# A change to a kernel

A Trainium2 kernel in raw Bass. Each change is traced through the code before it is run; then its result is given, and at the end why.

## The inputs

The reference program's inputs, by name, type and shape:

~~~text
x: float32 [4, 512, 512]
ctx_2048: float32 [4, 64, 512]
mask_BxS2_ik0: int32 [4, 64]
L0_xattn_Wq: float32 [512, 512]
L0_xattn_bq: float32 [512]
L0_xattn_Wk: float32 [512, 512]
L0_xattn_bk: float32 [512]
L0_xattn_Wv: float32 [512, 512]
L0_xattn_bv: float32 [512]
L0_xattn_Wo: float32 [512, 512]
L0_xattn_bo: float32 [512]
L0_xattn_ln_gamma: float32 [512]
L0_xattn_ln_beta: float32 [512]
L0_xattn_residual_scale: float32 []
L0_ffn_router_w: float32 [8, 512]
L0_ffn_down_w: float32 [8, 16, 512]
L0_ffn_up_w: float32 [8, 512, 16]
~~~

## The kernel

This version passes the check below. Parts that the changes do not touch are left out, as marked.

~~~python
from contextlib import ExitStack
import numpy as np
import concourse.bass as bass
from concourse import mybir
ALU = mybir.AluOpType
ACT = mybir.ActivationFunctionType
AX = mybir.AxisListType
F32 = mybir.dt.float32
F32R = mybir.dt.float32r
I32 = mybir.dt.int32
U8 = mybir.dt.uint8
P = 128
NH = 16
E = 8
EPS = 1e-5
RES_SCALE_MAX = 0.3
CLIP = 50.0
LIM = 10000.0
FLT_MAX = float(np.finfo(np.float32).max)
FLT_MIN = float(np.finfo(np.float32).tiny)
R_STEP = ["S0", "S1", "S2", "S3", "q2", "q3", "S4", "S5", "S6", "S7", "Q0", "W0", "W1", "Q1", "U0", "U1", "U2", "U3",
          "W2", "W3"]
R_FIRST = ["S0", "S1", "S2", "S3", "q2", "q3", "V0", "V1", "S4", "S5", "S6", "S7", "Q0", "W0", "W1", "Q1", "W2", "W3"]
R_LAST = ["S0", "S1", "S2", "S3", "q2", "q3", "S4", "S5", "S6", "S7", "W0", "W1", "U0", "W2", "U1", "W3", "U2", "U3", "U0+", "U1+", "U2+", "U3+"]
R_BEFORE = ["K0", "K1", "K2", "K3", "Q0", "Q1"]
T_STEP = ["n0", "n1", "h0", "h1", "h2", "h3", "n2", "n3", "c0", "c1", "a0", "c2", "c3", "a1"]
T_LAST = ["n0", "n1", "n2", "n3", "c0", "c1", "a0", "c2", "c3", "a1", "n0+", "n1+", "n2+", "n3+", "a0+", "a1+"]
V_LAST = ["f0", "v00", "f1", "v01", "v10", "v11", "v20", "f2", "f3", "v21", "v30", "v31", "f0+", "f1+", "f2+", "f3+"]
V_STEP = ["f0", "f1", "v00", "v01", "v10", "v11", "v20", "v21", "f2", "f3", "v30", "v31"]
CHUNK = ["Q0", "Q1", "q2", "q3"]
BEFORE, AFTER = -1, 4
def steps_of(order, first, last):
    parts = {b: list(order) for b in range(AFTER)}
    parts[0] = [u for u in order if u[0] not in first]
    parts[AFTER - 1] = last
    return parts
class Ring:
    def __init__(self, banks, parts, apart=""):
        self.banks = banks
        self.apart = apart
        self.all = [(part + u.count("+"), u.strip("+")) for part in sorted(parts) for u in parts[part]]
    def kind(self, use):
        return use[0] if use[0] in self.apart else ""
    def bank(self, part, use):
        return self.all.index((part, use)) % self.banks
    def count(self, part, use):
        return sum(self.kind(u) == self.kind(use) for _, u in self.all[:self.all.index((part, use)) + 1])
    def freed(self, part, use):
        at = self.all.index((part, use)) - self.banks
        return None if at < 0 else (self.kind(self.all[at][1]), self.count(*self.all[at]))
def build(nc, x, ctx_t, mask_t, wq_t, bq, wk_t, bk, wv_t, bv, wo_t, bo, gamma, beta, rs, router_t, down_t, up_t, out):
    B, S, H = x.shape
    T = ctx_t.shape[1] // B
    HD = H // NH
    EI = up_t.shape[0]
    EXP_I = EI // E
    KC = H // P
    NT = S // P
    NP = NH // 2
    VW = 2 * HD + 2
    FW = EI + E
    SCALE = 1.0 / float(np.sqrt(HD))
    EXP_HI = float(np.exp(np.float64(CLIP)))
    EXP_LO = float(np.exp(np.float64(-CLIP)))
    ONE = 1.0 + 1e-8
    assert T * 2 == P and H % P == 0 and S == NT * P and HD == 32 and NT == 4 and EI == P
    ring_r = Ring(4, {BEFORE: R_BEFORE, 0: R_FIRST, 1: R_STEP, 2: R_STEP, 3: R_LAST}, apart="SU")
    ring_t = Ring(2, {BEFORE: ["h0", "h1", "h2", "h3"], **steps_of(T_STEP, "na", T_LAST)})
    ring_v = Ring(2, {**steps_of(V_STEP, "f", V_LAST)})
    assert B == AFTER
    stack = ExitStack()
    with stack:
        def sb(name, shape, dt=F32):
            return stack.enter_context(nc.sbuf_tensor(name, shape, dt))
        def sem(name):
            return stack.enter_context(nc.semaphore(name))
        def split(name, shape):
            return sb(name + "_hi", shape, F32R), sb(name + "_lo", shape, F32R)
        xs = sb("xs", [P, B * NT, H])
        stage = sb("stage", [P, 2 * KC, H])
        wq_raw, probs = stage[:, 0:KC, :], stage[:, :, :]
        wv_raw, wo_raw = xs[:, 2 * NT:2 * NT + KC, :], xs[:, 3 * NT:3 * NT + KC, :]
        wk = sb("wk", [P, KC, H])
        att, x1n = wk, wk
        hs = sb("hs", [P, KC, H])
        cen = hs
        ctx_sb = stage[:, KC:KC + 2, :].rearrange("p a n -> p (a n)").rearrange("p (k n) -> p k n", k=KC)
        wq_hi, wq_lo = split("wq", [P, KC, H])
        wo_hi, wo_lo = split("wo", [P, KC, H])
        dr_raw = sb("dr_raw", [P, KC, FW])
# ... lines 91 to 96 left out
        dr_hi, dr_lo = dr_hl[:, :, 0, :], dr_hl[:, :, 1, :]
        up_hi, up_lo = split("up", [EI, H])
# ... lines 99 to 110 left out
        hid_lg = hidden[:, NT * EI:NT * (EI + FW)].rearrange("p (t n) -> p t n", t=NT)
# ... lines 112 to 114 left out
        bv_bc, up_raw = hidden[:, 0:H], hidden[:, H:2 * H]
# ... lines 116 to 147 left out
        n_mv = sb("n_mv", [P, NT, 2])
        n_ve = sb("n_ve", [P, NT])
        n_rstd = sb("n_rstd", [P, NT])
        n_bias = sb("n_bias", [P, NT])
        rz = sb("rz", [P, NT, 2, 4, 2])
        lmax = sb("lmax", [P, NT])
        lsub = sb("lsub", [P, NT, E])
# ... lines 155 to 161 left out
        def banks(name, n):
            return [stack.enter_context(nc.psum_tensor(f"{name}{i}", [P, 512], F32)) for i in range(n)]
        ps_r4 = stack.enter_context(nc.psum_tensor("ps_r", [P, 4 * 512], F32))
        ps_r = [ps_r4[:, 512 * k:512 * (k + 1)] for k in range(4)]
        ps_t, ps_v = banks("ps_t", 2), banks("ps_v", 2)
        x0_in, x0b_in, x1_in, x2_in, x3_in, ctx_in, wq_in, wk_in, wv_in, wo_in, ffn_in = [
            sem(n) for n in ("x0_in", "x0b_in", "x1_in", "x2_in", "x3_in", "ctx_in", "wq_in", "wk_in", "wv_in", "wo_in",
                             "ffn_in")]
# ... lines 170 to 173 left out
        s_full, v_full, v_free = sem("s_full"), sem("v_full"), sem("v_free")
# ... lines 175 to 182 left out
        wq_hi_ok, wq_lo_ok, wo_hi_ok, wo_lo_ok, ffn_hi_ok, ffn_lo_ok = [
            sem(n) for n in ("wq_hi_ok", "wq_lo_ok", "wo_hi_ok", "wo_lo_ok", "ffn_hi_ok", "ffn_lo_ok")]
# ... lines 185 to 189 left out
        rz_ok = sem("rz_ok")
        attt_hi_ok = sem("attt_hi_ok")
        xb_ok = sem("xb_ok")
        d_st_ok, d_mv_ok, d_ve_ok, d_rstd_ok, x1_ok = (
            sem("d_st_ok"), sem("d_mv_ok"), sem("d_ve_ok"), sem("d_rstd_ok"), sem("x1_ok"))
        n_st_ok, n_mv_ok, n_ve_ok, n_rstd_ok, x1n_ok, x1t_hi_ok = (
            sem("n_st_ok"), sem("n_mv_ok"), sem("n_ve_ok"), sem("n_rstd_ok"), sem("x1n_ok"), sem("x1t_hi_ok"))
        tanh_ok, cross_ok, lmax_ok, lsub_ok, lexp_ok = (
            sem("tanh_ok"), sem("cross_ok"), sem("lmax_ok"), sem("lsub_ok"), sem("lexp_ok"))
        diff_ok, beats_ok, rank_ok, kept_ok, lsum_ok, lrec_ok, gate_ok, hid_ok, hidg_ok, hidt_hi_ok = [
# ... lines 200 to 202 left out
        def wide(w):
            return w.rearrange("(k p) n -> p k n", p=P)
        x_tiles = x.rearrange("b (t p) h -> p (b t) h", p=P)
        out_tiles = out.rearrange("b (t p) h -> p (b t) h", p=P)
        def rows(v, n):
            return v.rearrange("(a h) -> a h", a=1).broadcast_to([n, H])
        @block.sync
        def _(sp):
            sp.dma_start(xs[:, 0:2, :], x_tiles[:, 0:2, :]).then_inc(x0_in, 16)
            sp.dma_start(xs[:, 2:NT, :], x_tiles[:, 2:NT, :]).then_inc(x0b_in, 16)
            sp.dma_start(ctx_sb[:, :, :], wide(ctx_t)).then_inc(ctx_in, 16)
            sp.dma_start(wk[:, :, :], wide(wk_t)).then_inc(wk_in, 16)
            sp.dma_start(wq_raw[:, :, :], wide(wq_t)).then_inc(wq_in, 16)
            sp.dma_start(wv_raw[:, :, :], wide(wv_t)).then_inc(wv_in, 16)
# ... lines 217 to 229 left out
            def store(bb, done):
                for t in range(NT):
                    sp.wait_ge(done, NT * bb + t + 1 if done is out_ok else t + 1)
                    sp.dma_start(out_tiles[:, bass.ds(NT * bb + t, 1), :],
                                 xs[:, bass.ds(NT * bb + t, 1), :]).then_inc(stored, 16)
# ... lines 235 to 239 left out
        def _(pe):
            def passes(dst, pairs, start=True, stop=True):
                n = len(pairs)
                for i, (w, m) in enumerate(pairs):
                    last = pe.matmul(dst, w, m, start=start and i == 0, stop=stop and i == n - 1)
                return last
            def three(hi_w, lo_w, hi_m, lo_m):
                return [(hi_w, hi_m), (hi_w, lo_m), (lo_w, hi_m)]
            def take(part, use):
                freed = ring_r.freed(part, use)
                if freed:
                    pe.wait_ge(mm_freed[freed[0]], freed[1])
                return ring_r.bank(part, use)
            def take_one(ring, part, use, free):
                freed = ring.freed(part, use)
                if freed:
                    pe.wait_ge(free, freed[1])
                return ring.bank(part, use)
            def transposes(part, use, src):
                bank = ps_t[take_one(ring_t, part, use, t_free)]
                for c in range(len(src)):
                    mmi = pe.transpose(bank[:, c * P:(c + 1) * P], src[c], ident[:, :])
                mmi.then_inc(t_full, 1)
            def chunks(buffer, t):
                return [buffer[:, t, c * P:(c + 1) * P] for c in range(KC)]
            def hs_transpose(part, bb, t):
                pe.wait_ge(hs_ok, NT * bb + t + 1)
                transposes(part, f"h{t}", chunks(hs, t))
            def query(part, m):
                k = take(part, CHUNK[m])
                if m == 0:
                    pe.wait_ge(t_free, ring_t.count(part, "h3"))
                pairs = []
                for c in range(KC):
                    cols = slice(m * P, (m + 1) * P)
                    pairs += three(wq_hi[:, c, cols], wq_lo[:, c, cols], hst_hi[:, :, c, :], hst_lo[:, :, c, :])
                passes(ps_r[k][:, :], pairs).then_inc(mm_full, 1)
            def keys(half):
                for m in range(KC):
                    bank = ps_r[ring_r.bank(BEFORE, f"K{m}")]
                    chunks_in = (2 * half, 2 * half + 1)
                    mmi = passes(bank[:, 0:B * T],
                                 [(wk[:, c, m * P:(m + 1) * P], ctx_clean[:, c, :]) for c in chunks_in],
                                 start=half == 0, stop=half == 1)
                    if half == 1:
                        mmi.then_inc(mm_full, 1)
            def values(j):
                k = take(0, f"V{j}")
                passes(ps_r[k][:, :], [(ctx_clean[:, c, j * P:(j + 1) * P], wv_raw[:, c, :]) for c in range(KC)]
                       ).then_inc(mm_full, 1)
            def scores(b, c):
                uses = [f"S{2 * c + i}" for i in range(2)]
                out = [ps_r[take(b, use)] for use in uses]
                for which, (k_part, q_part) in enumerate(((c, q_hi), (c, q_lo), (KC + c, q_hi))):
                    for i in range(2):
                        r = slice(2 * HD * i, 2 * HD * (i + 1))
                        mmi = pe.matmul(out[i][:, :], kbd[r, k_part, :], q_part[r, c, :],
                                        start=which == 0, stop=which == 2)
                        if which == 2:
                            mmi.then_inc(s_full, 1)
            def weigh(b, t, g):
                k = take_one(ring_v, b, f"v{t}{g}", v_free)
                if t == 0:
                    pe.wait_ge(probs_ok, KC * b + 2 * g + 2)
                for i in range(4):
                    p = 4 * g + i
                    mmi = pe.matmul(ps_v[k][:, i * VW:(i + 1) * VW], probs[:, p, t * P:(t + 1) * P],
                                    vbd[:, b, p, :], start=True, stop=True)
                mmi.then_inc(v_full, 1)
            def att_transpose(b, t):
                pe.wait_ge(v_free, ring_v.count(b, f"v{t}1"))
                transposes(b, f"c{t}", chunks(att, t))
            def project(b, t):
                pe.wait_ge(t_free, ring_t.count(b, f"c{t}"))
                k = take(b, f"W{t}")
                pairs = [(ones_k[:, :], bo_hl[:, :])]
                for c in range(KC):
                    pairs += three(attt_hi[:, t, c, :], attt_lo[:, t, c, :], wo_hi[:, c, :], wo_lo[:, c, :])
                passes(ps_r[k][:, :], pairs).then_inc(mm_full, 1)
            def x1n_transpose(part, bb, t):
                pe.wait_ge(x1n_ok, NT * bb + t + 1)
                transposes(part, f"n{t}", chunks(x1n, t))
            def down(part, tiles):
                for t in tiles:
                    k = take_one(ring_v, part, f"f{t}", v_free)
                    pe.wait_ge(t_free, ring_t.count(part, f"n{t}"))
                    both, cross = ps_v[k][:, 0:2 * FW], ps_v[k][:, FW:2 * FW]
                    for c in range(KC):
                        last = c == KC - 1
                        if last:
                            pe.matmul(cross, x1t_lo[:, t, c, :], dr_hi[:, c, :], start=False, stop=False)
                        mmi = pe.matmul(both, x1t_hi[:, t, c, :], dr_hl[:, c, :, :].rearrange("p a n -> p (a n)"),
                                        start=c == 0, stop=last)
                        if not last:
                            pe.matmul(cross, x1t_lo[:, t, c, :], dr_hi[:, c, :], start=False, stop=False)
                    mmi.then_inc(v_full, 1)
            def hid_transpose(part, bb, j):
                pe.wait_ge(hidg_ok, 2 * bb + j + 1)
                transposes(part, f"a{j}", [hidg[:, 2 * j + i, :] for i in range(2)])
            def up(part, t):
                if t % 2 == 0:
                    pe.wait_ge(t_free, ring_t.count(part, f"a{t // 2}"))
                k = take(part, f"U{t}")
                passes(ps_r[k][:, :], three(hidt_hi[:, t, :], hidt_lo[:, t, :], up_hi[:, :], up_lo[:, :])
                       ).then_inc(u_full, 1)
            def step(b, experts=True):
                pe.wait_ge(kbd_ok, 4 * (b + 1))
                pe.wait_ge(mm_free, ring_r.count(b - 1, "Q0"))
                scores(b, 0)
                pe.wait_ge(mm_free, ring_r.count(b - 1, "Q1"))
                if experts:
                    x1n_transpose(b, b - 1, 0)
                    x1n_transpose(b, b - 1, 1)
                scores(b, 1)
                query(b, 2)
                query(b, 3)
# ... lines 356 to 365 left out
                hs_transpose(b, b + 1, 0)
                hs_transpose(b, b + 1, 1)
                if not experts:
                    pe.wait_ge(mm_free, ring_r.count(0, "V1"))
                weigh(b, 0, 0)
                weigh(b, 0, 1)
                hs_transpose(b, b + 1, 2)
                hs_transpose(b, b + 1, 3)
                weigh(b, 1, 0)
                weigh(b, 1, 1)
                if experts:
                    x1n_transpose(b, b - 1, 2)
                    x1n_transpose(b, b - 1, 3)
                query(b, 0)
                att_transpose(b, 0)
                att_transpose(b, 1)
# ... lines 382 to 404 left out
            def last_step(b):
                pe.wait_ge(kbd_ok, 4 * (b + 1))
                pe.wait_ge(mm_free, ring_r.count(b - 1, "Q0"))
                scores(b, 0)
                pe.wait_ge(mm_free, ring_r.count(b - 1, "Q1"))
                x1n_transpose(b, b - 1, 0)
                scores(b, 1)
                query(b, 2)
                query(b, 3)
                pe.wait_ge(mm_free, ring_r.count(b, "q2"))
                scores(b, 2)
                x1n_transpose(b, b - 1, 1)
                down(b, (0,))
                pe.wait_ge(mm_free, ring_r.count(b, "q3"))
                scores(b, 3)
                weigh(b, 0, 0)
                x1n_transpose(b, b - 1, 2)
                down(b, (1,))
                weigh(b, 0, 1)
                weigh(b, 1, 0)
                weigh(b, 1, 1)
                x1n_transpose(b, b - 1, 3)
                att_transpose(b, 0)
                weigh(b, 2, 0)
                down(b, (2,))
                down(b, (3,))
                att_transpose(b, 1)
                weigh(b, 2, 1)
                project(b, 0)
                hid_transpose(b, b - 1, 0)
                weigh(b, 3, 0)
                att_transpose(b, 2)
                weigh(b, 3, 1)
                project(b, 1)
                up(b, 0)
                att_transpose(b, 3)
                project(b, 2)
                up(b, 1)
                hid_transpose(b, b - 1, 1)
                project(b, 3)
                x1n_transpose(AFTER, b, 0)
                x1n_transpose(AFTER, b, 1)
                down(AFTER, (0,))
                up(b, 2)
                down(AFTER, (1,))
                x1n_transpose(AFTER, b, 2)
                up(b, 3)
                x1n_transpose(AFTER, b, 3)
                down(AFTER, (2,))
                hid_transpose(AFTER, b, 0)
                down(AFTER, (3,))
                up(AFTER, 0)
                up(AFTER, 1)
                hid_transpose(AFTER, b, 1)
                up(AFTER, 2)
                up(AFTER, 3)
# ... lines 461 to 481 left out
        def _(act):
            def hi(part, use, dst, done):
                act.wait_ge(t_full, ring_t.count(part, use))
                c = dst.shape[1]
                act.copy(dst, ps_t[ring_t.bank(part, use)][:, 0:c * P].rearrange("p (c n) -> p c n", c=c)
                         ).then_inc(done, 1)
            def hs_norm(bb, t):
                if bb == 0:
                    act.wait_ge(ln_rstd_ok, 3 * (t // 2) + 3)
                else:
                    act.wait_ge(ln_rstd_ok, 6 + 3 * bb)
                if bb >= 2:
                    act.wait_ge(x1_ok, NT * (bb - 2) + t + 1)
                tile = NT * bb + t
                act.activation(hs[:, t, :], xs[:, bass.ds(tile, 1), :], ACT.Identity,
                               bias=ln_bias[:, bass.ds(tile, 1)], scale=ln_rstd[:, bass.ds(tile, 1)]
                               ).then_inc(hs_ok, 1)
            def x1_norm(bb, t):
                act.wait_ge(n_rstd_ok, 2 * (NT * bb + t + 1))
                act.activation(x1n[:, t, :], xs[:, NT * bb + t, :], ACT.Identity, bias=n_bias[:, t:t + 1],
                               scale=n_rstd[:, t:t + 1]).then_inc(x1n_ok, 1)
            def query_hi(part, m):
                act.wait_ge(mm_full, ring_r.count(part, CHUNK[m]))
                act.activation(q_hi[:, m, :], ps_r[ring_r.bank(part, CHUNK[m])][:, :], ACT.Identity,
                               bias=bq_sb[:, m:m + 1]).then_inc(q_hi_ok, 1)
            def key_hi(m):
                act.wait_ge(mm_full, ring_r.count(BEFORE, f"K{m}"))
                act.activation(k_hl[:, 0, m, :], ps_r[ring_r.bank(BEFORE, f"K{m}")][:, 0:B * T], ACT.Identity,
                               bias=bk_sb[:, m:m + 1]).then_inc(k_hi_ok, 1)
            def exp_scores(b, c):
                k = ring_r.bank(b, f"S{2 * c}")
                act.wait_ge(s_full, NP * b + 2 * c + 2)
                act.activation(probs[:, 2 * c:2 * c + 2, :],
                               ps_r4[:, 512 * k:512 * (k + 2)].rearrange("p (c n) -> p c n", c=2), ACT.Exp, scale=SCALE
                               ).then_inc(exp_ok, 2)
            def hs_hi(part, t):
                hi(part, f"h{t}", hst_hi[:, t, :, :], hst_hi_ok)
            def att_hi(b, t):
                hi(b, f"c{t}", attt_hi[:, t, :, :], attt_hi_ok)
            def x1_hi(part, t):
                hi(part, f"n{t}", x1t_hi[:, t, :, :], x1t_hi_ok)
            def hid_hi(part, j):
                hi(part, f"a{j}", hidt_hi[:, 2 * j:2 * j + 2, :], hidt_hi_ok)
            def hidden_tanh(part, j):
                act.wait_ge(v_free, ring_v.count(part, f"f{2 * j + 1}"))
                act.activation(hid_tanh[:, 2 * j:2 * j + 2, :], hid[:, 2 * j:2 * j + 2, :], ACT.Tanh, scale=0.5
                               ).then_inc(tanh_ok, 1)
            def exp_logits(bb, j):
                act.wait_ge(lsub_ok, 2 * bb + j + 1)
                act.activation(lexp[:, 2 * j:2 * j + 2, :], lsub[:, 2 * j:2 * j + 2, :], ACT.Exp).then_inc(lexp_ok, 1)
            def key_blocks(bb):
                cols = bass.ts(bb, T)
                for h in range(4):
                    r = slice(HD * h, HD * (h + 1))
                    act.copy(kbd[r, :, T * (h % 2):T * (h % 2) + T],
                             k_hl[r, :, :, cols].rearrange("p a c n -> p (a c) n")).then_inc(kbd_ok, 1)
            def cross(part, tiles):
                for t in tiles:
                    act.wait_ge(v_full, ring_v.count(part, f"f{t}"))
                    act.copy(hid_lg[:, t, :], ps_v[ring_v.bank(part, f"f{t}")][:, FW:2 * FW]).then_inc(cross_ok, 1)
            def take_up(part, bb, t):
                act.wait_ge(u_full, ring_r.count(part, f"U{t}"))
                if bb:
                    act.wait_ge(out_ok, NT * (bb - 1) + t + 1)
                act.copy(up_out[:, t, :], ps_r[ring_r.bank(part, f"U{t}")][:, :]).then_inc(u_free, 1)
            def step(b, experts=True):
                exp_scores(b, 0)
# ... lines 549 to 560 left out
                query_hi(b, 3)
                if not experts:
                    act.wait_ge(ffn_in, 48)
                    act.copy(dr_hi[:, :, :], dr_raw[:, :, :]).then_inc(ffn_hi_ok, 1)
                    act.copy(up_hi[:, :], up_raw[:, :]).then_inc(ffn_hi_ok, 1)
                hs_norm(b + 1, 0)
                hs_norm(b + 1, 1)
# ... lines 568 to 577 left out
                if experts:
                    hidden_tanh(b, 0)
                    exp_logits(b - 1, 0)
                    x1_norm(b - 1, 2)
                    x1_norm(b - 1, 3)
                    x1_hi(b, 2)
                    x1_hi(b, 3)
                query_hi(b, 0)
                att_hi(b, 0)
                att_hi(b, 1)
                act.wait_ge(s_full, NP * b + NP)
                key_blocks(b + 1)
                if experts:
                    cross(b, (2, 3))
                    hid_hi(b, 0)
                    hidden_tanh(b, 1)
# ... lines 594 to 598 left out
                    hid_hi(b, 1)
                    for t in range(NT):
                        take_up(b, b - 1, t)
                x1_norm(b, 0)
                x1_norm(b, 1)
            def last_step(b):
                exp_scores(b, 0)
                x1_hi(b, 0)
                exp_scores(b, 1)
                query_hi(b, 2)
                query_hi(b, 3)
                exp_scores(b, 2)
                x1_hi(b, 1)
                cross(b, (0,))
                x1_norm(b - 1, 2)
                exp_scores(b, 3)
                x1_hi(b, 2)
                cross(b, (1,))
                x1_norm(b - 1, 3)
                hidden_tanh(b, 0)
                x1_hi(b, 3)
                att_hi(b, 0)
                cross(b, (2,))
                cross(b, (3,))
                att_hi(b, 1)
                exp_logits(b - 1, 0)
                hid_hi(b, 0)
                hidden_tanh(b, 1)
                att_hi(b, 2)
                x1_norm(b, 0)
                take_up(b, b - 1, 0)
                att_hi(b, 3)
                exp_logits(b - 1, 1)
                hid_hi(b, 1)
                x1_hi(AFTER, 0)
                x1_norm(b, 1)
                x1_hi(AFTER, 1)
                cross(AFTER, (0,))
                take_up(b, b - 1, 1)
                x1_norm(b, 2)
                cross(AFTER, (1,))
                x1_hi(AFTER, 2)
                hidden_tanh(AFTER, 0)
                exp_logits(b, 0)
                x1_norm(b, 3)
                x1_hi(AFTER, 3)
                take_up(b, b - 1, 2)
                cross(AFTER, (2,))
                take_up(b, b - 1, 3)
                hid_hi(AFTER, 0)
                cross(AFTER, (3,))
                hidden_tanh(AFTER, 1)
                exp_logits(b, 1)
                hid_hi(AFTER, 1)
            def wo_high(c):
                act.copy(wo_hi[:, c, :], wo_raw[:, c, :]).then_inc(wo_hi_ok, 1)
            act.wait_ge(rs_step, 1)
            act.activation(act_first[:, :], act_first[:, :], ACT.Exp)
            act.dma_start(bk_sb[:, :], bk).then_inc(bqk_in, 16)
            act.dma_start(bq_sb[:, :], bq).then_inc(bqk_in, 16)
            for half in range(2):
                act.dma_start(mask_sb[half * T:(half + 1) * T, :], mask_t).then_inc(mask_in, 16)
            act.dma_start(rs_raw[:, :], rs.broadcast_to([P, 1])).then_inc(rs_bo_in, 16)
            act.dma_start(bo_raw[0:1, :], rows(bo, 1)).then_inc(rs_bo_in, 16)
            act.dma_start(bo_raw[32:33, :], rows(bo, 1)).then_inc(rs_bo_in, 16)
# ... lines 664 to 687 left out
        def _(dve):
            def hold(semaphore, value):
                dve.wait_ge(semaphore, value)
                dve.nop(nofuse=True)
            def ln_stats(tiles):
                for t in tiles:
                    dve.bn_stats(ln_st[:, t, :], xs[:, t, :]).then_inc(ln_st_ok, 1)
                for t in tiles:
                    dve.wait_ge(ln_st_ok, t + 1)
                    dve.bn_aggr(ln_mv[:, t, :], ln_st[:, t, :]).then_inc(ln_mv_ok, 1)
            def lo(part, use, dst, hi_part, hi_ok, n):
                dve.wait_ge(hi_ok, n)
                c = dst.shape[1]
                src = ps_t[ring_t.bank(part, use)][:, 0:c * P].rearrange("p (c n) -> p c n", c=c)
                dve.tensor_tensor(dst, src, hi_part.bitcast(F32), ALU.subtract).then_inc(t_free, 1)
            def hs_lo(part, bb, t):
                lo(part, f"h{t}", hst_lo[:, t, :, :], hst_hi[:, t, :, :], hst_hi_ok, NT * bb + t + 1)
            def att_lo(b, t):
                lo(b, f"c{t}", attt_lo[:, t, :, :], attt_hi[:, t, :, :], attt_hi_ok, NT * b + t + 1)
            def x1_lo(part, bb, t):
                lo(part, f"n{t}", x1t_lo[:, t, :, :], x1t_hi[:, t, :, :], x1t_hi_ok, NT * bb + t + 1)
            def hid_lo(part, bb, j):
                ts = slice(2 * j, 2 * j + 2)
                lo(part, f"a{j}", hidt_lo[:, ts, :], hidt_hi[:, ts, :], hidt_hi_ok, 2 * bb + j + 1)
            def query_lo(part, bb, m):
                dve.wait_ge(q_hi_ok, KC * bb + m + 1)
                dve.scalar_tensor_tensor(q_lo[:, m, :], ps_r[ring_r.bank(part, CHUNK[m])][:, :], bq_sb[:, m:m + 1],
                                         q_hi[:, m, :].bitcast(F32), ALU.add, ALU.subtract).then_inc(mm_free, 1)
            def key_lo(m):
                dve.wait_ge(k_hi_ok, m + 1)
                dve.scalar_tensor_tensor(k_hl[:, 1, m, :], ps_r[ring_r.bank(BEFORE, f"K{m}")][:, 0:B * T],
                                         bk_sb[:, m:m + 1], k_hl[:, 0, m, :].bitcast(F32), ALU.add, ALU.subtract
                                         ).then_inc(mm_free, 1)
# ... lines 721 to 730 left out
                            dve.wait_ge(v_ok, 3 * (j + 1))
                        dve.tensor_tensor(vbd[rows_out, 2 * j + i, :, s * HD:(s + 1) * HD], src, bias, ALU.add
                                          ).then_inc(mm_free if final else v_ok, 1)
            def clip(b, c):
                ps = slice(2 * c, 2 * c + 2)
                dve.wait_ge(exp_ok, NP * b + 2 * c + 2)
                dve.tensor_scalar(probs[:, ps, :], probs[:, ps, :], EXP_LO, exp_max[:, b:b + 1], ALU.max, ALU.min
                                  ).then_inc(probs_ok, 1)
            def normalise(b, halves):
                def values_of(half):
                    return ps_v[ring_v.bank(b, f"v{half}")][:, 0:4 * VW].rearrange("p (n w) -> p n w", n=4)
                def reciprocals(half):
                    t, g = int(half[0]), int(half[1])
                    dve.wait_ge(v_full, ring_v.count(b, f"v{half}"))
                    dve.reciprocal(rz[:, t, g, :, :], values_of(half)[:, :, 2 * HD:VW]).then_inc(rz_ok, 1)
                def product(half):
                    t, g = int(half[0]), int(half[1])
                    order = [u[1:] for u in V_STEP if u[0] == "v"]
                    dve.wait_ge(rz_ok, 2 * NT * b + order.index(half) + 1)
                    dve.tensor_tensor(att[:, t, 4 * 2 * HD * g:4 * 2 * HD * (g + 1)].rearrange(
                                          "p (n s d) -> p n s d", n=4, s=2),
                                      values_of(half)[:, :, 0:2 * HD].rearrange("p n (s d) -> p n s d", s=2),
                                      rz[:, t, g, :, :].unsqueeze(3).broadcast_to([P, 4, 2, HD]), ALU.mult
                                      ).then_inc(v_free, 1)
                reciprocals(halves[0])
                for half, following in zip(halves, halves[1:]):
# ... lines 757 to 759 left out
            def centre(b, tiles):
# ... lines 761 to 768 left out
                for t in tiles:
                    dve.wait_ge(d_mv_ok, n[t])
                    dve.scalar_tensor_tensor(cen[:, t, :], bank[t][:, :], d_mv[:, t, 0:1], gamma_rs[:, :],
                                             ALU.subtract, ALU.mult).then_inc(mm_free, 1)
            def residual(bb, tiles, centred):
                n = {t: NT * bb + t + 1 for t in tiles}
                x_tile = {t: xs[:, NT * bb + t, :] for t in tiles}
                dve.wait_ge(xb_ok, NT * bb + NT)
                for t in tiles:
                    dve.wait_ge(mm_free, centred[t])
                    dve.wait_ge(d_rstd_ok, n[t])
                    dve.scalar_tensor_tensor(x_tile[t], cen[:, t, :], d_rstd[:, t:t + 1], x_tile[t], ALU.mult, ALU.add
                                             ).then_inc(x1_ok, 1)
                for t in tiles:
                    hold(x1_ok, n[t])
                    dve.bn_stats(n_st[:, t, :], x_tile[t]).then_inc(n_st_ok, 1)
                for t in tiles:
                    hold(n_st_ok, n[t])
                    dve.bn_aggr(n_mv[:, t, :], n_st[:, t, :]).then_inc(n_mv_ok, 1)
            def add_cross(part, bb, tiles):
                for t in tiles:
                    bank = ps_v[ring_v.bank(part, f"f{t}")]
                    dve.wait_ge(cross_ok, NT * bb + t + 1)
                    dve.tensor_tensor(hid_lg[:, t, :], bank[:, 0:FW], hid_lg[:, t, :], ALU.add).then_inc(v_free, 1)
            def largest(part, bb, j):
                n, ts = 2 * bb + j + 1, slice(2 * j, 2 * j + 2)
                dve.wait_ge(v_free, ring_v.count(part, f"f{2 * j + 1}"))
                dve.tensor_reduce(lmax[:, ts], lg[:, ts, :], AX.X, ALU.max).then_inc(lmax_ok, 1)
                dve.wait_ge(lmax_ok, n)
                dve.tensor_tensor(lsub[:, ts, :], lg[:, ts, :], lmax[:, ts].unsqueeze(2).broadcast_to([P, 2, E]),
                                  ALU.subtract).then_inc(lsub_ok, 1)
            def router(part, bb, j):
                add_cross(part, bb, (2 * j, 2 * j + 1))
                largest(part, bb, j)
# ... lines 803 to 831 left out
            def finish(t):
                dve.wait_ge(u_full, ring_r.count(AFTER, f"U{t}"))
                xt = xs[:, NT * (B - 1) + t, :]
                dve.tensor_tensor(xt, ps_r[ring_r.bank(AFTER, f"U{t}")][:, :], xt, ALU.add).then_inc(last_ok, 1)
            def tile_residual(b, t):
                residual(b, (t,), {t: ring_r.count(b, f"W{t}")})
            def last_residual(part):
                residual(part - 1, (2, 3), {t: ring_r.count(part - 1, f"W{t}") for t in (2, 3)})
            def step(b, experts=True):
# ... lines 841 to 859 left out
                    router(b, b - 1, 0)
                clip(b, 3)
                if not experts:
                    dve.wait_ge(gamma_in, 16)
                    dve.tensor_scalar(gamma_rs[:, :], gamma_bc[:, :], rs_sb[:, :], None, ALU.mult).then_inc(rs_step, 1)
                hs_lo(b, b + 1, 0)
                hs_lo(b, b + 1, 1)
# ... lines 867 to 964 left out
            def wq_low(c):
                dve.wait_ge(wq_hi_ok, c + 1)
                dve.tensor_tensor(wq_lo[:, c, :], wq_raw[:, c, :], wq_hi[:, c, :].bitcast(F32), ALU.subtract
                                  ).then_inc(wq_lo_ok, 1)
            def clean(half):
                cs, n = slice(2 * half, 2 * half + 2), 4 * half
                dve.tensor_scalar(ctx_finite[:, cs, :], ctx_sb[:, cs, :], 0.0, 0.0, ALU.mult, ALU.is_equal
                                  ).then_inc(ctx_part, 1)
                dve.tensor_scalar(ctx_lim[:, cs, :], ctx_sb[:, cs, :], -LIM, LIM, ALU.max, ALU.min
                                  ).then_inc(ctx_part, 1)
                dve.tensor_tensor(ctx_notnan[:, cs, :], ctx_sb[:, cs, :], ctx_sb[:, cs, :], ALU.is_equal
                                  ).then_inc(ctx_part, 1)
                dve.wait_ge(ctx_part, n + 3)
                dve.copy_predicated(ctx_clean[:, cs, :], ctx_notnan[:, cs, :], ctx_lim[:, cs, :]).then_inc(ctx_part, 1)
                dve.wait_ge(ctx_part, n + 4)
                dve.copy_predicated(ctx_clean[:, cs, :], ctx_finite[:, cs, :], ctx_sb[:, cs, :]).then_inc(ctx_ok, 1)
# ... lines 981 to 1021 left out
        def _(pool):
# ... lines 1023 to 1035 left out
            def add_beta(bb):
                for t in range(NT):
                    xt = xs[:, NT * bb + t, :]
                    pool.tensor_tensor(xt, xt, beta_bc[:, :], ALU.add).then_inc(xb_ok, 1)
            def residual_powers(bb, tiles):
                for t in tiles:
                    n = NT * bb + t + 1
                    pool.wait_ge(d_mv_ok, n)
                    pool.tensor_scalar(d_ve[:, t:t + 1], d_mv[:, t, 1:2], rs_sq[:, :], EPS, ALU.mult, ALU.add
                                       ).then_inc(d_ve_ok, 1)
                    pool.wait_ge(d_ve_ok, n)
                    pool.tensor_tensor(d_rstd[:, t:t + 1], d_ve[:, t:t + 1], minus_half[:, 0:1], ALU.pow
                                       ).then_inc(d_rstd_ok, 1)
            def x1_powers(bb, tiles):
                for t in tiles:
                    n = NT * bb + t + 1
                    pool.wait_ge(n_mv_ok, n)
                    pool.tensor_scalar(n_ve[:, t:t + 1], n_mv[:, t, 1:2], 1.0, EPS, ALU.mult, ALU.add
                                       ).then_inc(n_ve_ok, 1)
                    pool.wait_ge(n_ve_ok, n)
                    pool.tensor_tensor(n_rstd[:, t:t + 1], n_ve[:, t:t + 1], minus_half[:, 0:1], ALU.pow
                                       ).then_inc(n_rstd_ok, 1)
                    pool.wait_ge(n_rstd_ok, 2 * n - 1)
                    pool.tensor_scalar(n_bias[:, t:t + 1], n_mv[:, t, 0:1], n_rstd[:, t:t + 1], -1.0, ALU.mult, ALU.mult
                                       ).then_inc(n_rstd_ok, 1)
            def add_up(bb, t):
                pool.wait_ge(u_free, NT * bb + t + 1)
                xt = xs[:, NT * bb + t, :]
                pool.tensor_tensor(xt, up_out[:, t, :], xt, ALU.add).then_inc(out_ok, 1)
            def rivals(part, bb, j):
                ts = slice(2 * j, 2 * j + 2)
                mine = lg[:, ts, :].unsqueeze(3).broadcast_to([P, 2, E, E])
                other = lg[:, ts, :].unsqueeze(2).broadcast_to([P, 2, E, E])
                pool.wait_ge(v_free, ring_v.count(part, f"f{2 * j + 1}"))
                pool.tensor_tensor(diff[:, ts, :, :], other, mine, ALU.subtract).then_inc(diff_ok, 1)
            def step(b, experts=True):
                if experts:
                    x1_powers(b - 1, (2, 3))
# ... lines 1074 to 1093 left out
            def last_step(b):
                x1_powers(b - 1, (2,))
                x1_powers(b - 1, (3,))
                rivals(b, b - 1, 0)
                residual_powers(b, (0,))
                rivals(b, b - 1, 1)
                x1_powers(b, (0,))
                residual_powers(b, (1,))
                residual_powers(b, (2,))
                x1_powers(b, (1,))
                residual_powers(b, (3,))
                add_up(b - 1, 0)
                x1_powers(b, (2,))
                add_up(b - 1, 1)
                x1_powers(b, (3,))
                rivals(AFTER, b, 0)
                add_up(b - 1, 2)
                rivals(AFTER, b, 1)
                add_up(b - 1, 3)
            pool.memset(ctx_clean[:, :, :], 0.0).then_inc(zeroed, 1)
            pool.memset(ident[:, :], 0.0).then_inc(zeroed, 1)
            pool.memset(least[:, :, :], -FLT_MIN).then_inc(zeroed, 1)
            pool.wait_ge(zeroed, 3)
            pool.affine_select(out=ident[:, :], in_=ident[:, :], compare_op=ALU.not_equal, fill=1.0, base=0,
                               pattern=[[-1, P]], channel_multiplier=1).then_inc(ident_ok, 1)
# ... lines 1119 to 1139 left out
                pool.wait_ge(wo_hi_ok, c + 1)
                pool.tensor_tensor(wo_lo[:, c, :], wo_raw[:, c, :], wo_hi[:, c, :].bitcast(F32), ALU.subtract
                                   ).then_inc(wo_lo_ok, 1)
            pool.wait_ge(ffn_in, 48)
            pool.wait_ge(ffn_hi_ok, 1)
            pool.tensor_tensor(dr_lo[:, :, :], dr_raw[:, :, :], dr_hi[:, :, :].bitcast(F32), ALU.subtract
                               ).then_inc(ffn_lo_ok, 1)
            pool.wait_ge(ffn_hi_ok, 2)
            pool.tensor_tensor(up_lo[:, :], up_raw[:, :], up_hi[:, :].bitcast(F32), ALU.subtract
                               ).then_inc(ffn_lo_ok, 1)
            pool.wait_ge(beta_in, 16)
            pool.wait_ge(hs_ok, NT)
# ... lines 1152 to 1157 left out
def _transposed(a):
    return np.ascontiguousarray(np.swapaxes(a, -1, -2))
def kernel(x, ctx_2048, mask_BxS2_ik0, L0_xattn_Wq, L0_xattn_bq, L0_xattn_Wk, L0_xattn_bk, L0_xattn_Wv, L0_xattn_bv,
# ... lines 1161 to 1165 left out
    H = x.shape[-1]
# ... lines 1167 to 1186 left out
    args = [nc.dram_tensor(n, v.shape, mybir.dt.from_np(v.dtype), kind="ExternalInput").ap() for n, v in arrays.items()]
    args.append(nc.dram_tensor("out", x.shape, mybir.dt.float32, kind="ExternalOutput").ap())
# ... lines 1189 to 1192 left out
~~~

## The check

Each version is built for the chip and then run in the instruction-level simulator with its race detector on. The run must end, and the outputs must be finite and agree with the reference within bounds. A version can fail by a data race, a semaphore race, a deadlock, NaN or inf, wrong values, a read of memory that it has not written, or a refusal by the build. The simulator fills memory that was never written with NaN and refuses most reads of bytes that still belong to an earlier tile.

## Change 1, to the kernel above

~~~diff
--- before.py
+++ after.py
@@ -26,6 +26,7 @@
 T_STEP = ["n0", "n1", "h0", "h1", "h2", "h3", "n2", "n3", "c0", "c1", "a0", "c2", "c3", "a1"]
 T_LAST = ["n0", "n1", "n2", "n3", "c0", "c1", "a0", "c2", "c3", "a1", "n0+", "n1+", "n2+", "n3+", "a0+", "a1+"]
 V_LAST = ["f0", "v00", "f1", "v01", "v10", "v11", "v20", "f2", "f3", "v21", "v30", "v31", "f0+", "f1+", "f2+", "f3+"]
+V_FIRST = ["m0", "v00", "v01", "v10", "v11", "v20", "v21", "v30", "v31"]
 V_STEP = ["f0", "f1", "v00", "v01", "v10", "v11", "v20", "v21", "f2", "f3", "v30", "v31"]
 CHUNK = ["Q0", "Q1", "q2", "q3"]
 BEFORE, AFTER = -1, 4
@@ -66,7 +67,7 @@
     assert T * 2 == P and H % P == 0 and S == NT * P and HD == 32 and NT == 4 and EI == P
     ring_r = Ring(4, {BEFORE: R_BEFORE, 0: R_FIRST, 1: R_STEP, 2: R_STEP, 3: R_LAST}, apart="SU")
     ring_t = Ring(2, {BEFORE: ["h0", "h1", "h2", "h3"], **steps_of(T_STEP, "na", T_LAST)})
-    ring_v = Ring(2, {**steps_of(V_STEP, "f", V_LAST)})
+    ring_v = Ring(2, {**steps_of(V_STEP, "f", V_LAST), 0: V_FIRST})
     assert B == AFTER
     stack = ExitStack()
     with stack:
@@ -81,7 +82,7 @@
         wq_raw, probs = stage[:, 0:KC, :], stage[:, :, :]
         wv_raw, wo_raw = xs[:, 2 * NT:2 * NT + KC, :], xs[:, 3 * NT:3 * NT + KC, :]
         wk = sb("wk", [P, KC, H])
-        att, x1n = wk, wk
+        att = wk
         hs = sb("hs", [P, KC, H])
         cen = hs
         ctx_sb = stage[:, KC:KC + 2, :].rearrange("p a n -> p (a n)").rearrange("p (k n) -> p k n", k=KC)
@@ -148,7 +149,7 @@
         n_mv = sb("n_mv", [P, NT, 2])
         n_ve = sb("n_ve", [P, NT])
         n_rstd = sb("n_rstd", [P, NT])
-        n_bias = sb("n_bias", [P, NT])
+        average = sb("average", [P, P])
         rz = sb("rz", [P, NT, 2, 4, 2])
         lmax = sb("lmax", [P, NT])
         lsub = sb("lsub", [P, NT, E])
@@ -190,10 +191,11 @@
         rz_ok = sem("rz_ok")
         attt_hi_ok = sem("attt_hi_ok")
         xb_ok = sem("xb_ok")
+        average_ok, ffn_centred = sem("average_ok"), sem("ffn_centred")
         d_st_ok, d_mv_ok, d_ve_ok, d_rstd_ok, x1_ok = (
             sem("d_st_ok"), sem("d_mv_ok"), sem("d_ve_ok"), sem("d_rstd_ok"), sem("x1_ok"))
-        n_st_ok, n_mv_ok, n_ve_ok, n_rstd_ok, x1n_ok, x1t_hi_ok = (
-            sem("n_st_ok"), sem("n_mv_ok"), sem("n_ve_ok"), sem("n_rstd_ok"), sem("x1n_ok"), sem("x1t_hi_ok"))
+        n_st_ok, n_mv_ok, n_ve_ok, n_rstd_ok, x1t_hi_ok = (
+            sem("n_st_ok"), sem("n_mv_ok"), sem("n_ve_ok"), sem("n_rstd_ok"), sem("x1t_hi_ok"))
         tanh_ok, cross_ok, lmax_ok, lsub_ok, lexp_ok = (
             sem("tanh_ok"), sem("cross_ok"), sem("lmax_ok"), sem("lsub_ok"), sem("lexp_ok"))
         diff_ok, beats_ok, rank_ok, kept_ok, lsum_ok, lrec_ok, gate_ok, hid_ok, hidg_ok, hidt_hi_ok = [
@@ -316,9 +318,14 @@
                 for c in range(KC):
                     pairs += three(attt_hi[:, t, c, :], attt_lo[:, t, c, :], wo_hi[:, c, :], wo_lo[:, c, :])
                 passes(ps_r[k][:, :], pairs).then_inc(mm_full, 1)
-            def x1n_transpose(part, bb, t):
-                pe.wait_ge(x1n_ok, NT * bb + t + 1)
-                transposes(part, f"n{t}", chunks(x1n, t))
+            def x1_transpose(part, bb, t):
+                pe.wait_ge(x1_ok, NT * bb + t + 1)
+                transposes(part, f"n{t}", chunks(xs, NT * bb + t))
+            def expert_means():
+                k = take_one(ring_v, 0, "m0", v_free)
+                pe.wait_ge(average_ok, 1)
+                pe.wait_ge(ffn_in, 48)
+                passes(ps_v[k][:, 0:FW], [(average[:, :], dr_raw[:, c, :]) for c in range(KC)]).then_inc(v_full, 1)
             def down(part, tiles):
                 for t in tiles:
                     k = take_one(ring_v, part, f"f{t}", v_free)
@@ -348,8 +355,8 @@
                 scores(b, 0)
                 pe.wait_ge(mm_free, ring_r.count(b - 1, "Q1"))
                 if experts:
-                    x1n_transpose(b, b - 1, 0)
-                    x1n_transpose(b, b - 1, 1)
+                    x1_transpose(b, b - 1, 0)
+                    x1_transpose(b, b - 1, 1)
                 scores(b, 1)
                 query(b, 2)
                 query(b, 3)
@@ -366,6 +373,7 @@
                 hs_transpose(b, b + 1, 0)
                 hs_transpose(b, b + 1, 1)
                 if not experts:
+                    expert_means()
                     pe.wait_ge(mm_free, ring_r.count(0, "V1"))
                 weigh(b, 0, 0)
                 weigh(b, 0, 1)
@@ -374,8 +382,8 @@
                 weigh(b, 1, 0)
                 weigh(b, 1, 1)
                 if experts:
-                    x1n_transpose(b, b - 1, 2)
-                    x1n_transpose(b, b - 1, 3)
+                    x1_transpose(b, b - 1, 2)
+                    x1_transpose(b, b - 1, 3)
                 query(b, 0)
                 att_transpose(b, 0)
                 att_transpose(b, 1)
@@ -407,23 +415,23 @@
                 pe.wait_ge(mm_free, ring_r.count(b - 1, "Q0"))
                 scores(b, 0)
                 pe.wait_ge(mm_free, ring_r.count(b - 1, "Q1"))
-                x1n_transpose(b, b - 1, 0)
+                x1_transpose(b, b - 1, 0)
                 scores(b, 1)
                 query(b, 2)
                 query(b, 3)
                 pe.wait_ge(mm_free, ring_r.count(b, "q2"))
                 scores(b, 2)
-                x1n_transpose(b, b - 1, 1)
+                x1_transpose(b, b - 1, 1)
                 down(b, (0,))
                 pe.wait_ge(mm_free, ring_r.count(b, "q3"))
                 scores(b, 3)
                 weigh(b, 0, 0)
-                x1n_transpose(b, b - 1, 2)
+                x1_transpose(b, b - 1, 2)
                 down(b, (1,))
                 weigh(b, 0, 1)
                 weigh(b, 1, 0)
                 weigh(b, 1, 1)
-                x1n_transpose(b, b - 1, 3)
+                x1_transpose(b, b - 1, 3)
                 att_transpose(b, 0)
                 weigh(b, 2, 0)
                 down(b, (2,))
@@ -442,14 +450,14 @@
                 up(b, 1)
                 hid_transpose(b, b - 1, 1)
                 project(b, 3)
-                x1n_transpose(AFTER, b, 0)
-                x1n_transpose(AFTER, b, 1)
+                x1_transpose(AFTER, b, 0)
+                x1_transpose(AFTER, b, 1)
                 down(AFTER, (0,))
                 up(b, 2)
                 down(AFTER, (1,))
-                x1n_transpose(AFTER, b, 2)
+                x1_transpose(AFTER, b, 2)
                 up(b, 3)
-                x1n_transpose(AFTER, b, 3)
+                x1_transpose(AFTER, b, 3)
                 down(AFTER, (2,))
                 hid_transpose(AFTER, b, 0)
                 down(AFTER, (3,))
@@ -496,10 +504,6 @@
                 act.activation(hs[:, t, :], xs[:, bass.ds(tile, 1), :], ACT.Identity,
                                bias=ln_bias[:, bass.ds(tile, 1)], scale=ln_rstd[:, bass.ds(tile, 1)]
                                ).then_inc(hs_ok, 1)
-            def x1_norm(bb, t):
-                act.wait_ge(n_rstd_ok, 2 * (NT * bb + t + 1))
-                act.activation(x1n[:, t, :], xs[:, NT * bb + t, :], ACT.Identity, bias=n_bias[:, t:t + 1],
-                               scale=n_rstd[:, t:t + 1]).then_inc(x1n_ok, 1)
             def query_hi(part, m):
                 act.wait_ge(mm_full, ring_r.count(part, CHUNK[m]))
                 act.activation(q_hi[:, m, :], ps_r[ring_r.bank(part, CHUNK[m])][:, :], ACT.Identity,
@@ -538,7 +542,9 @@
             def cross(part, tiles):
                 for t in tiles:
                     act.wait_ge(v_full, ring_v.count(part, f"f{t}"))
-                    act.copy(hid_lg[:, t, :], ps_v[ring_v.bank(part, f"f{t}")][:, FW:2 * FW]).then_inc(cross_ok, 1)
+                    act.wait_ge(n_rstd_ok, NT * (part - 1) + t + 1)
+                    act.activation(hid_lg[:, t, :], ps_v[ring_v.bank(part, f"f{t}")][:, FW:2 * FW], ACT.Identity,
+                                   scale=n_rstd[:, t:t + 1]).then_inc(cross_ok, 1)
             def take_up(part, bb, t):
                 act.wait_ge(u_full, ring_r.count(part, f"U{t}"))
                 if bb:
@@ -561,7 +567,6 @@
                 query_hi(b, 3)
                 if not experts:
                     act.wait_ge(ffn_in, 48)
-                    act.copy(dr_hi[:, :, :], dr_raw[:, :, :]).then_inc(ffn_hi_ok, 1)
                     act.copy(up_hi[:, :], up_raw[:, :]).then_inc(ffn_hi_ok, 1)
                 hs_norm(b + 1, 0)
                 hs_norm(b + 1, 1)
@@ -578,8 +583,6 @@
                 if experts:
                     hidden_tanh(b, 0)
                     exp_logits(b - 1, 0)
-                    x1_norm(b - 1, 2)
-                    x1_norm(b - 1, 3)
                     x1_hi(b, 2)
                     x1_hi(b, 3)
                 query_hi(b, 0)
@@ -587,6 +590,9 @@
                 att_hi(b, 1)
                 act.wait_ge(s_full, NP * b + NP)
                 key_blocks(b + 1)
+                if not experts:
+                    act.wait_ge(ffn_centred, 1)
+                    act.copy(dr_hi[:, :, :], dr_raw[:, :, :]).then_inc(ffn_hi_ok, 1)
                 if experts:
                     cross(b, (2, 3))
                     hid_hi(b, 0)
@@ -599,8 +605,6 @@
                     hid_hi(b, 1)
                     for t in range(NT):
                         take_up(b, b - 1, t)
-                x1_norm(b, 0)
-                x1_norm(b, 1)
             def last_step(b):
                 exp_scores(b, 0)
                 x1_hi(b, 0)
@@ -610,11 +614,9 @@
                 exp_scores(b, 2)
                 x1_hi(b, 1)
                 cross(b, (0,))
-                x1_norm(b - 1, 2)
                 exp_scores(b, 3)
                 x1_hi(b, 2)
                 cross(b, (1,))
-                x1_norm(b - 1, 3)
                 hidden_tanh(b, 0)
                 x1_hi(b, 3)
                 att_hi(b, 0)
@@ -625,22 +627,18 @@
                 hid_hi(b, 0)
                 hidden_tanh(b, 1)
                 att_hi(b, 2)
-                x1_norm(b, 0)
                 take_up(b, b - 1, 0)
                 att_hi(b, 3)
                 exp_logits(b - 1, 1)
                 hid_hi(b, 1)
                 x1_hi(AFTER, 0)
-                x1_norm(b, 1)
                 x1_hi(AFTER, 1)
                 cross(AFTER, (0,))
                 take_up(b, b - 1, 1)
-                x1_norm(b, 2)
                 cross(AFTER, (1,))
                 x1_hi(AFTER, 2)
                 hidden_tanh(AFTER, 0)
                 exp_logits(b, 0)
-                x1_norm(b, 3)
                 x1_hi(AFTER, 3)
                 take_up(b, b - 1, 2)
                 cross(AFTER, (2,))
@@ -731,6 +729,13 @@
                             dve.wait_ge(v_ok, 3 * (j + 1))
                         dve.tensor_tensor(vbd[rows_out, 2 * j + i, :, s * HD:(s + 1) * HD], src, bias, ALU.add
                                           ).then_inc(mm_free if final else v_ok, 1)
+            def centre_experts():
+                dve.wait_ge(v_full, ring_v.count(0, "m0"))
+                dve.tensor_tensor(dr_raw[:, :, :], dr_raw[:, :, :],
+                                  ps_v[ring_v.bank(0, "m0")][:, 0:FW].unsqueeze(1).broadcast_to([P, KC, FW]),
+                                  ALU.subtract).then_inc(ffn_centred, 1)
+                dve.wait_ge(ffn_centred, 1)
+                dve.nop(nofuse=True)
             def clip(b, c):
                 ps = slice(2 * c, 2 * c + 2)
                 dve.wait_ge(exp_ok, NP * b + 2 * c + 2)
@@ -789,7 +794,8 @@
                 for t in tiles:
                     bank = ps_v[ring_v.bank(part, f"f{t}")]
                     dve.wait_ge(cross_ok, NT * bb + t + 1)
-                    dve.tensor_tensor(hid_lg[:, t, :], bank[:, 0:FW], hid_lg[:, t, :], ALU.add).then_inc(v_free, 1)
+                    dve.scalar_tensor_tensor(hid_lg[:, t, :], bank[:, 0:FW], n_rstd[:, t:t + 1], hid_lg[:, t, :],
+                                             ALU.mult, ALU.add).then_inc(v_free, 1)
             def largest(part, bb, j):
                 n, ts = 2 * bb + j + 1, slice(2 * j, 2 * j + 2)
                 dve.wait_ge(v_free, ring_v.count(part, f"f{2 * j + 1}"))
@@ -860,6 +866,7 @@
                     router(b, b - 1, 0)
                 clip(b, 3)
                 if not experts:
+                    centre_experts()
                     dve.wait_ge(gamma_in, 16)
                     dve.tensor_scalar(gamma_rs[:, :], gamma_bc[:, :], rs_sb[:, :], None, ALU.mult).then_inc(rs_step, 1)
                 hs_lo(b, b + 1, 0)
@@ -1055,9 +1062,6 @@
                     pool.wait_ge(n_ve_ok, n)
                     pool.tensor_tensor(n_rstd[:, t:t + 1], n_ve[:, t:t + 1], minus_half[:, 0:1], ALU.pow
                                        ).then_inc(n_rstd_ok, 1)
-                    pool.wait_ge(n_rstd_ok, 2 * n - 1)
-                    pool.tensor_scalar(n_bias[:, t:t + 1], n_mv[:, t, 0:1], n_rstd[:, t:t + 1], -1.0, ALU.mult, ALU.mult
-                                       ).then_inc(n_rstd_ok, 1)
             def add_up(bb, t):
                 pool.wait_ge(u_free, NT * bb + t + 1)
                 xt = xs[:, NT * bb + t, :]
@@ -1112,6 +1116,7 @@
                 add_up(b - 1, 3)
             pool.memset(ctx_clean[:, :, :], 0.0).then_inc(zeroed, 1)
             pool.memset(ident[:, :], 0.0).then_inc(zeroed, 1)
+            pool.memset(average[:, :], 1.0 / H).then_inc(average_ok, 1)
             pool.memset(least[:, :, :], -FLT_MIN).then_inc(zeroed, 1)
             pool.wait_ge(zeroed, 3)
             pool.affine_select(out=ident[:, :], in_=ident[:, :], compare_op=ALU.not_equal, fill=1.0, base=0,
@@ -1140,12 +1145,11 @@
                 pool.wait_ge(wo_hi_ok, c + 1)
                 pool.tensor_tensor(wo_lo[:, c, :], wo_raw[:, c, :], wo_hi[:, c, :].bitcast(F32), ALU.subtract
                                    ).then_inc(wo_lo_ok, 1)
-            pool.wait_ge(ffn_in, 48)
             pool.wait_ge(ffn_hi_ok, 1)
-            pool.tensor_tensor(dr_lo[:, :, :], dr_raw[:, :, :], dr_hi[:, :, :].bitcast(F32), ALU.subtract
+            pool.tensor_tensor(up_lo[:, :], up_raw[:, :], up_hi[:, :].bitcast(F32), ALU.subtract
                                ).then_inc(ffn_lo_ok, 1)
             pool.wait_ge(ffn_hi_ok, 2)
-            pool.tensor_tensor(up_lo[:, :], up_raw[:, :], up_hi[:, :].bitcast(F32), ALU.subtract
+            pool.tensor_tensor(dr_lo[:, :, :], dr_raw[:, :, :], dr_hi[:, :, :].bitcast(F32), ALU.subtract
                                ).then_inc(ffn_lo_ok, 1)
             pool.wait_ge(beta_in, 16)
             pool.wait_ge(hs_ok, NT)
~~~

### Trace

1. The diff, hunk by hunk.
- `V_FIRST` is new and becomes part 0 of `ring_v`: `m0`, then the eight `v` uses. Two PSUM banks, `ps_v`.
- `x1n` is dropped; `att` alone keeps `wk`.
- `n_bias` goes; `average` [P, P] F32 arrives.
- Semaphores `average_ok` and `ffn_centred` are new; `x1n_ok` goes.
- PE: `x1_transpose` reads `xs` after `x1_ok`; `expert_means` writes `ps_v` and increments `v_full`. Call sites are renamed.
- ACT: `x1_norm` goes; `cross` scales by `n_rstd`; the `dr_hi` copy moves behind `key_blocks(b + 1)` and waits on `ffn_centred`.
- DVE: `centre_experts` rewrites `dr_raw`; `add_cross` multiplies by `n_rstd`.
- Pool: the `n_bias` operation goes, `average` is filled, and the order of `up_lo` and `dr_lo` is swapped.

2. Algebra. The old expert input was (x1 - mean) * rstd. With the column mean over H taken from each column of `dr_raw`, x1 @ W' equals (x1 - mean) @ W, and rstd can come after. `average` holds 1/H everywhere, and KC matmuls of [P, P] against [P, FW] put each column mean on all 128 partitions. FW = 128 + 8 = 136, which fits one bank of 512 fp32. The broadcast of that result over KC has the shape of `dr_raw`. The algebra closes.

3. Operand legality. `centre_experts` has one PSUM input and one SBUF input on VectorE; `add_cross` has one PSUM tensor, an SBUF tensor and a [P, 1] scalar. The Trainium skill allows VectorE at most one tensor input from PSUM, and pointer scalars do not count. Both are legal. `average` is filled by Pool in SBUF before `average_ok`, and PE waits for 1.

4. `n_rstd` counts. Pool now increments once per tile, so tile t of batch part - 1 reaches `NT * (part - 1) + t + 1`; part 1, t 0 gives 1, part 2, t 1 gives 6, and AFTER, t 3 gives 16. `cross` waits exactly those. `add_cross` follows through `cross_ok`.

5. Can `n_rstd[:, t]` be overwritten by the next batch before `add_cross` reads it? In the last step, `project(b, 0)` follows `weigh(b, 2, 1)`, whose ring wait is the release of `f2`; `project(b, 1)` follows `weigh(b, 3, 0)`, which waits for `f3`. The next `n_mv` of a tile needs its projection. So the read comes first there. In middle steps `v00` and `v01` wait for `f0` and `f1`, and `v30` and `v31` wait for `f2` and `f3`, ahead of W2 and W3 in `R_STEP`. Closed.

6. `x1_transpose` reads `xs` after `x1_ok` at `NT * bb + t + 1`, incremented by the residual's write of that tile. The later writers, `add_up` and `finish`, depend on `up`, which depends on the hidden layer made from that transpose. Closed.

7. The new `m0` in the ring. Part 0 numbers: `m0` index 0 (count 1), `v00` 1 (2), `v01` 2 (3), `v10` 3 (4), `v11` 4 (5), `v20` 5 (6), `v21` 6 (7), `v30` 7 (8), `v31` 8 (9). Question: does every use increment both `v_full` and `v_free` once? For `v_full`, `expert_means` ends with `.then_inc(v_full, 1)` and each `weigh` does too, so 9 in all. For `v_free`, the printed increments are `product` (`).then_inc(v_free, 1)`) and `add_cross`. `centre_experts`, the only reader of `m0`, ends with `ALU.subtract).then_inc(ffn_centred, 1)`, a wait and a bare `dve.nop(nofuse=True)`. It never increments `v_free`. Part 0 therefore yields 8 increments against a count of 9.

8. First trips with that shortage. `weigh(0, 0, 0)`: index 1 - 2 < 0, no wait. `weigh(0, 0, 1)`: `freed` is `m0`, wait `v_free >= 1`. The only available increment is the product of `v00`. `normalise` issues `reciprocals(halves[0])` and then loops over `half, following`; the loop body is left out. If it issues `reciprocals(following)` before `product(half)`, DVE waits for `v_full` 3 from `v01`, while PE holds `v01` for the product of `v00`: a cycle at once. If not, `v01` merely runs late.

9. Without relying on that body: `att_transpose(0, 0)` waits for `ring_v.count(0, "v01")` = 3, met by the products of `v00`, `v01` and `v10`, the last issued earlier on PE by `weigh(b, 1, 0)`. `v31` waits for `count(v21)` = 7, met by `v00` to `v30`. `att_transpose(0, 3)`, whose use `c3` is in `T_STEP` for part 0, waits for `count(0, "v31")` = 9. Part 0 supplies 8. The ninth can come only from `add_cross` of `f0` in part 1, which needs `down` of part 1. In ring order that transpose belongs to part 0 and `down` to part 1, so PE stands before the instruction that would release it. The call site is left out, but its definition and ring use are printed.

10. Can the shortage produce a race first? Each `v_free` wait now needs the release of one use later than intended, so waits become stricter, never looser. The bank of `m0` is reused by `v01` only after the product of `v00`.

11. Remaining places. `hs_norm(1, 0)` now precedes the `dr_hi` copy on ACT, while Pool waits for `ffn_hi_ok` 2 before its later work; if batch 1's `ln_power` lies behind that wait, a second cycle exists. That position is left out. The `ffn_lo_ok` waits on PE are left out as well; `down` of part 1 needs `x1_ok`, which needs `xb_ok` from Pool work presumably queued after `dr_lo`, so this stays secondary.

12. Weighing. The algebra, the operands and the `n_rstd` lifetime hold. The certain fault is the missing `v_free` release for `m0`: PE waits for 9 with 8 obtainable, and probably stops even sooner at `weigh(0, 0, 1)` against DVE's `reciprocals`. The forecast is a hang in step 0, with no earlier race or wrong value foreseen.

Verdict before the run: it deadlocks (chance of passing: 3 in 100).

### Result

The version deadlocked.

~~~text
DeadlockException: Deadlock detected!
simulate(): machine quiescent with 30 timeline(s) still parked — deadlock:
  core 0 I-1554: parked on SemWait { wait: SyncWait { sync_type: semaphore, id: 120, ant_name: Some("t_full"), wait_mode: sem_ge_imm, wait_value: Some(7), wait_reg: None }, receive_overhead_ns: 8 }
  core 0 I-1979: parked on SemWait { wait: SyncWait { sync_type: semaphore, id: 123, ant_name: Some("v_full"), wait_mode: sem_ge_imm, wait_value: Some(3), wait_reg: None }, receive_overhead_ns: 7 }
[cut]
~~~

## Trying a fix

Step 8 found it: `v_full` 3 is `v01`, awaited by `reciprocals` before the product of `v00`, while `m0` never releases `v_free` 1. `t_full` 7 is part 0's `h2`, queued on PE behind that `weigh`. The message is cut there. One `v_free` increment by the subtraction, the bank's only reader, is missing.

~~~diff
--- before.py
+++ after.py
@@ -192,5 +192,5 @@
         attt_hi_ok = sem("attt_hi_ok")
         xb_ok = sem("xb_ok")
-        average_ok, ffn_centred = sem("average_ok"), sem("ffn_centred")
+        average_ok = sem("average_ok")
         d_st_ok, d_mv_ok, d_ve_ok, d_rstd_ok, x1_ok = (
             sem("d_st_ok"), sem("d_mv_ok"), sem("d_ve_ok"), sem("d_rstd_ok"), sem("x1_ok"))
@@ -592,5 +592,5 @@
                 key_blocks(b + 1)
                 if not experts:
-                    act.wait_ge(ffn_centred, 1)
+                    act.wait_ge(v_free, ring_v.count(0, "m0"))
                     act.copy(dr_hi[:, :, :], dr_raw[:, :, :]).then_inc(ffn_hi_ok, 1)
                 if experts:
@@ -734,6 +734,6 @@
                 dve.tensor_tensor(dr_raw[:, :, :], dr_raw[:, :, :],
                                   ps_v[ring_v.bank(0, "m0")][:, 0:FW].unsqueeze(1).broadcast_to([P, KC, FW]),
-                                  ALU.subtract).then_inc(ffn_centred, 1)
-                dve.wait_ge(ffn_centred, 1)
+                                  ALU.subtract).then_inc(v_free, 1)
+                dve.wait_ge(v_free, ring_v.count(0, "m0"))
                 dve.nop(nofuse=True)
             def clip(b, c):
~~~

The subtraction becomes release 1, so part 0 supplies all 9. DVE waits for it before any product, and ACT may use the same count to copy the centred `dr_raw`. Reaching `t_full` 7 needed `h0` and `h1` of batch 1 transposed, so `hs_norm(1, 0)` was not blocked behind Pool. The remaining risk is a left-out `ffn_lo_ok` wait that counts on the old order of `dr_lo` and `up_lo`. A pass is likely. Chance of passing: 85 in 100.

The patched version passed the check.

The run confirms the forecast and the missing release; it was not run on a chip. The patch cures the fault, adds no wait beyond the change's own and gives nothing up. Only `m0`'s reader is single: "the bank's only reader" is false, since `v01` reuses that bank. The loop body of `normalise` is left out, but the wait parked at `v_full` 3 bears out the `reciprocals` order. "Before any product" and `h0`, `h1` coming first on ACT rest on left-out lines.

## Why change 1 failed

The rule comes from the code's own counting: each use of a ring raises every later target of its kind by one, so each use that a later wait counts owes one increment of the free semaphore, given once its bank has been read. Before the change, part 0 of `ring_v` held the eight `v` uses alone, and `product` released each of them. A chip would hang likewise (not run), since the Trainium skill names unsatisfiable semaphore waits as a cause of hangs.

The trace in hindsight. Steps 7 and 8 decided it. The message supports step 8's first branch over its "merely runs late" branch; step 9's later stop at 9 was not reached.

Recounted: indices 0 to 8, counts 1 to 9, `v21` at 7, `v31` at 9, all right.

Step 8 rested on the left-out `normalise` body, and step 9 on an unprinted call site. Step 11's "a second cycle exists" was conditional on unprinted positions; the patched version keeps that order and runs, so it has no such cycle. Its "presumably queued" was a guess.

To carry over. When a change adds a use to a counted ring, check that its last reader increments the free semaphore of its kind, since the later waits that count this use now need that release.
